# A change to a kernel

A Trainium2 kernel in raw Bass. Each change is traced through the code before it is run; then its result is given, and at the end why.

## The inputs

From the reference program:

~~~python
kernel_name = 'mk_conv_preact_d1_conv_nchw256_40c0e1'
_drawn_inputs = setup_inputs
def setup_inputs(seed: int = 0):
    np.random.seed(seed)
    _w = jnp.asarray
    def _rec_inputs():
        import jax
        import jax.numpy as jnp
        _gk = jax.random.key(seed)
        x = -0.0003929 + 0.9999 * jax.random.normal(jax.random.fold_in(_gk, 1), (4, 256, 256, 64), jnp.float32)
        return x
    x = _rec_inputs()
    def _L0_conv_setup():
        import jax, jax.numpy as jnp
        import numpy as np
        from jax import lax
        def _dct_mat(N):
            n = np.arange(N)
            k = np.arange(N)[:, None]
            return jnp.asarray(2.0 * np.cos(np.pi * (2 * n + 1) * k / (2 * N)), jnp.float32)
        def _idct_mat(N):
            n = np.arange(N)[:, None]
            k = np.arange(N)
            w = np.ones(N)
            w[0] = 0.5
            return jnp.asarray(w * np.cos(np.pi * (2 * n + 1) * k / (2 * N)) / N, jnp.float32)
        def _l2norm(x, eps=1e-12):
            n = jnp.sqrt(jnp.sum(x * x, axis=-1, keepdims=True))
            return x / jnp.maximum(n, eps)
        key = jax.random.key(seed)
        ks = jax.random.split(key, 10)
        B, H, W, C = (4, 256, 256, 64)
        heads, dim_head = (4, 16)
        hd = heads * dim_head
        s = 0.05
        return {'x_input': jax.random.normal(ks[0], (B, H, W, C), jnp.float32), 'Wq': jax.random.normal(ks[1], (C, hd), jnp.float32) * s, 'Wk': jax.random.normal(ks[2], (C, hd), jnp.float32) * s, 'Wv': jax.random.normal(ks[3], (C, hd), jnp.float32) * s, 'rescale': jnp.ones((heads, 1, 1), jnp.float32), 'proj_w': jax.random.normal(ks[4], (hd, C), jnp.float32) * s, 'proj_b': jnp.zeros((C,), jnp.float32), 'c1a_w': jax.random.normal(ks[5], (C, C, 1, 1), jnp.float32) * s, 'c1b_w': jax.random.normal(ks[6], (C, 1, 3, 3), jnp.float32) * s, 'c2_w': jax.random.normal(ks[7], (C, C, 1, 1), jnp.float32) * s, 'coef_emb': jax.random.uniform(ks[8], (H, W), jnp.float32)}
    _L0_conv_all = _L0_conv_setup()
    _L0_conv_in = {k: v for k, v in _L0_conv_all.items() if k in ('Wq', 'Wk', 'Wv', 'rescale', 'proj_w', 'proj_b', 'c1a_w', 'c1b_w', 'c2_w', 'coef_emb', )}
    del _L0_conv_all
    return {
        "x": x,
        "L0_conv_Wq": _L0_conv_in["Wq"],
        "L0_conv_Wk": _L0_conv_in["Wk"],
        "L0_conv_Wv": _L0_conv_in["Wv"],
        "L0_conv_rescale": _L0_conv_in["rescale"],
        "L0_conv_proj_w": _L0_conv_in["proj_w"],
        "L0_conv_proj_b": _L0_conv_in["proj_b"],
        "L0_conv_c1a_w": _L0_conv_in["c1a_w"],
        "L0_conv_c1b_w": _L0_conv_in["c1b_w"],
        "L0_conv_c2_w": _L0_conv_in["c2_w"],
        "L0_conv_coef_emb": _L0_conv_in["coef_emb"],
    }
def setup_inputs(seed=0):
    import zlib
    import numpy as np
    out = dict(_drawn_inputs(seed))
    spreads = {'L0_conv_rescale': (1.0, 0.6), 'L0_conv_proj_b': (0.0, 0.8)}
    factors = {'L0_conv_Wq': 8.0,
     'L0_conv_Wk': 8.0,
     'L0_conv_Wv': 6.187,
     'L0_conv_proj_w': 6.238,
     'L0_conv_c1a_w': 8.0,
     'L0_conv_c1b_w': 8.0}
    for name, (base, spread) in spreads.items():
        noise = np.random.default_rng([zlib.crc32(name.encode()), seed]).standard_normal(out[name].shape)
        drawn = base * np.exp(spread * noise) if base else spread * noise
        out[name] = jnp.asarray(drawn.astype(out[name].dtype))
    for name, factor in factors.items():
        out[name] = (out[name] * factor).astype(out[name].dtype)
    return out
~~~

## The kernel

This version passes the check below. Parts that the changes do not touch are left out, as marked.

~~~python
from contextlib import ExitStack
import concourse.bass as bass
from concourse import mybir
F32 = mybir.dt.float32
ALU = mybir.AluOpType
ACT = mybir.ActivationFunctionType
AX = mybir.AxisListType
P = 128
B, H, W, C = 4, 256, 256, 64
GROUP_ROWS = 8
K = 8
HEADS, DH = 4, 16
BANK = 512
HW = W // 2
COLS = HW * C
QUARTERS = 4
QCOLS = COLS // QUARTERS
TILES = QCOLS // BANK
BATCH = 2
F_TILES = 2 * TILES
XN_CREDIT = 4 * TILES * QUARTERS
LEFT_BANKS, RIGHT_BANKS = 2, 4
STRIPS = H // 2 // K
ROWS = K + 2
NB = W // K
T2 = NB // 2
TAPS = 9
PE_TAPS = 2
DVE_TAPS = TAPS - PE_TAPS
ACT_ORDER = ([("dct", j) for j in range(5)] + [("c1", j) for j in range(5)] + [("qk", j) for j in range(8)]
             + [("v", j) for j in range(4)] + [("t", j) for j in range(4)] + [("idct", j) for j in range(4)]
             + [("c2", j) for j in range(3)] + [("u", j) for j in range(4)] + [("c2", 3), ("none", 0)])
DVE_ORDER = ([("norm", 0), ("s", 0), ("rk", 0), ("s", 1), ("rk", 1)] + [("low", j) for j in range(4)])
ACT_TILES, DVE_TILES = len(ACT_ORDER), len(DVE_ORDER)
ACT_BANKS, DVE_BANKS, CONV_BANKS = 3, 3, 2
ACT_IDX = {name: i for i, name in enumerate(ACT_ORDER)}
DVE_IDX = {name: i for i, name in enumerate(DVE_ORDER)}
LAST = STRIPS * B
ACT_CREDIT = ACT_TILES - 4
assert ACT_TILES % ACT_BANKS == 0 and DVE_TILES % DVE_BANKS == 0
WT = 8
I_STEPS = HW // WT // 2
def forward_phase(nc, x, y_dram, dct, group_avg, psum):
    with ExitStack() as ctx:
        def sb(name, shape):
            return ctx.enter_context(nc.sbuf_tensor("f_" + name, shape, F32))
        def sem(name):
            return ctx.enter_context(nc.semaphore("f_" + name))
# ... lines 49 to 65 left out
        zeroed = sem("zeroed")
# ... lines 67 to 102 left out
            def _(pool):
                with pool.Fori(0, B) as b:
                    for q in range(QUARTERS):
                        pool.wait_ge(xn_ready, b * XN_CREDIT + (q + 1) * 4 * TILES)
                        for k in range(2):
                            pool.dma_start(x_sb[:, k, :, q * QCOLS:(q + 1) * QCOLS],
                                           x_view[b, :, k, :, q * QCOLS:(q + 1) * QCOLS]).then_inc(x_loaded[q], 16)
# ... lines 110 to 170 left out
                        def normalise(t):
                            act.wait_ge(right_full, (b * QUARTERS + q) * F_TILES + 2 * t + 2)
                            for g in range(2):
                                for k in range(2):
                                    nc.scalar.activation(
                                        xn[:, t % 2, g, k, :], x_sb[:, k, g, bass.ds(q * QCOLS + t * BANK, BANK)],
                                        ACT.Identity, bias=shift[:, k:k + 1], scale=rstd[:, k:k + 1]
                                    ).then_inc(xn_ready, 1)
# ... lines 179 to 212 left out
def mix_phase(nc, y_dram, z_dram, w, psum):
    with ExitStack() as ctx:
        def sb(name, shape):
            return ctx.enter_context(nc.sbuf_tensor("m_" + name, shape, F32))
        def sem(name):
            return ctx.enter_context(nc.semaphore("m_" + name))
# ... lines 219 to 223 left out
        eye32 = sb("eye32", [P, 32])
# ... lines 225 to 232 left out
        rescale = sb("rescale", [P, 1])
        coef = sb("coef", [P, K, W])
        one_minus = sb("one_minus", [P, K, W])
        y_st = sb("y_st", [P, 2, ROWS, 2, C])
        xd = sb("xd", [P, NB, K * K])
        xh = sb("xh", [P, 2, W])
        h1 = sb("h1", [P, ROWS, W + 2])
        xc = sb("xc", [P, K, W])
        base = sb("base", [P, K, W])
        hi = sb("hi", [P, K, W])
        qk = sb("qk", [P, T2, 2, P])
        sq = sb("sq", [P, T2, 2, P])
        norm = sb("norm", [P, 2, 2 * T2])
        rnorm = sb("rnorm", [P, 2, 2 * T2])
        rq = sb("rq", [P, 2 * T2])
        diag_rk = sb("diag_rk", [P, 2 * T2, 32])
# ... lines 249 to 259 left out
        zeroed = sem("zeroed")
# ... lines 261 to 265 left out
        act_full = sem("act_full")
        act_emptied = sem("act_emptied")
# ... lines 268 to 270 left out
        rnorm_ready = sem("rnorm_ready")
        rq_ready = sem("rq_ready")
        diag_ready = sem("diag_ready")
# ... lines 274 to 280 left out
        xc_ready = sem("xc_ready")
        base_step = sem("base_step")
        hi_step = sem("hi_step")
        conv_full = sem("conv_full")
        tap_step = sem("tap_step")
        conv_emptied = sem("conv_emptied")
        normed = sem("normed")
        z_ready = sem("z_ready")
        z_stored = sem("z_stored")
        def before(order, rnd, name):
            skipped = 0
            if isinstance(rnd, int):
                skipped = ACT_IDX["t", 0]
            return rnd * len(order) + order[name] - skipped
        def bank_of(order, rnd, name):
            n = before(order, rnd, name) if isinstance(rnd, int) else order[name]
            return psum[:, n % ACT_BANKS if order is ACT_IDX else ACT_BANKS + n % DVE_BANKS, :]
        def conv_bank(i):
            return psum[:, ACT_BANKS + DVE_BANKS + i % CONV_BANKS, :]
        def act_bank(rnd, *name):
            return bank_of(ACT_IDX, rnd, name)
        def dve_bank(rnd, *name):
            return bank_of(DVE_IDX, rnd, name)
        def act_filled(rnd, *name):
            return before(ACT_IDX, rnd, name) + ACT_CREDIT + 1
        def dve_filled(rnd, *name):
            return before(DVE_IDX, rnd, name) + 1
        def act_has(rnd, *name):
            return before(ACT_IDX, rnd, name) + ACT_BANKS + 1
        def dve_has(rnd, *name):
            return before(DVE_IDX, rnd, name) + DVE_BANKS + 1
        def rows_view(t, r0, n):
            return t[:].rearrange("p w (r k) -> p r w k", k=K)[:, r0:r0 + n]
        with nc.Block() as block:
            @block.sync
            def _(sp):
# ... lines 317 to 338 left out
                with sp.Fori(0, STRIPS) as s:
                    load_y(s, 0)
                    sp.wait_ge(dve_emptied, s * B * DVE_TILES + DVE_BANKS)
                    sp.wait_ge(zeroed, 1)
                    for half in range(2):
                        sp.dma_start(coef[half * C:(half + 1) * C],
# ... lines 345 to 349 left out
            def _(pool):
                nc.gpsimd.memset(wts[:], 0.0).then_inc(zeroed, 1)
                nc.gpsimd.memset(attn[:], 0.0).then_inc(zeroed, 1)
                nc.gpsimd.memset(ap[:], 0.0).then_inc(zeroed, 1)
                nc.gpsimd.memset(h1[:], 0.0).then_inc(zeroed, 1)
                nc.gpsimd.memset(spare[:], 0.0).then_inc(zeroed, 1)
                nc.gpsimd.memset(one[:], 1.0).then_inc(zeroed, 1)
                nc.gpsimd.memset(hi[:], 0.0).then_inc(hi_step, 1)
                nc.gpsimd.memset(base[:, 0, 0:1], 0.0).then_inc(base_step, 1)
                nc.gpsimd.memset(z[:], 0.0).then_inc(zeroed, 1)
                nc.gpsimd.memset(out[:, 0, 0, 0, 0:1], 0.0).then_inc(z_stored, 1)
                pool.wait_ge(consts_loaded, 7 * 16)
                pool.wait_ge(weights_loaded, 24 * 16)
                pool.wait_ge(zeroed, 7)
                with pool.Fori(0, STRIPS) as s:
                    pool.wait_ge(coef_loaded, s * 32 + 32)
                    nc.gpsimd.tensor_tensor(one_minus[:].rearrange("p r w -> p (r w)"),
                                            one[:].to_broadcast([P, K * W]), coef[:].rearrange("p r w -> p (r w)"),
                                            ALU.subtract).then_inc(one_minus_ready, 1)
                    with pool.Fori(0, B) as b:
                        it = pool.snap(s * B + b)
                        def x_conv(i):
                            pool.wait_ge(conv_emptied, it * 4 + CONV_BANKS + i + 1)
                            part = xc[:, 2 * i:2 * i + 2, :].rearrange("p r (w k) -> p r w k", k=K)
                            nc.gpsimd.tensor_tensor(part, part, rows_view(xd, 2 * i, 2), ALU.add
                                                    ).then_inc(xc_ready, 1)
                        def x_base(i):
                            rows = slice(2 * i, 2 * i + 2)
                            pool.wait_ge(xc_ready, it * 4 + i + 1)
                            nc.gpsimd.tensor_tensor(base[:, rows], xc[:, rows], one_minus[:, rows], ALU.mult
                                                    ).then_inc(base_step, 1)
                            pool.wait_ge(base_step, it * 8 + 2 * i + 2)
                            part = base[:, rows, :].rearrange("p r (w k) -> p r w k", k=K)
                            nc.gpsimd.tensor_tensor(part, part, rows_view(xd, 2 * i, 2), ALU.add
                                                    ).then_inc(base_step, 1)
                        def x_high(i):
                            rows = slice(2 * i, 2 * i + 2)
                            pool.wait_ge(act_emptied, act_has(it, "c2", i))
                            nc.gpsimd.tensor_tensor(hi[:, rows], hi[:, rows], one_minus[:, rows], ALU.mult
                                                    ).then_inc(hi_step, 1)
                            pool.wait_ge(base_step, it * 8 + 2 * i + 3)
                            pool.wait_ge(hi_step, it * 8 + 2 * i + 2)
                            nc.gpsimd.tensor_tensor(hi[:, rows], hi[:, rows], base[:, rows], ALU.add
                                                    ).then_inc(hi_step, 1)
                        for i in range(3):
                            x_conv(i)
                            x_base(i)
                        pool.wait_ge(rnorm_ready, it + 1)
                        nc.gpsimd.tensor_tensor(diag_rk[:], rnorm[:, 1, :].unsqueeze(2).to_broadcast([P, 2 * T2, 32]),
                                                eye32[:].unsqueeze(1).to_broadcast([P, 2 * T2, 32]), ALU.mult
                                                ).then_inc(diag_ready, 1)
                        nc.gpsimd.tensor_scalar(rq[:], rnorm[:, 0, :], rescale[:, 0:1], None, ALU.mult
                                                ).then_inc(rq_ready, 1)
                        x_conv(3)
                        x_base(3)
                        for i in range(4):
                            x_high(i)
            @block.scalar
            def _(act):
                act.wait_ge(zeroed, 7)
                nc.scalar.activation(row_sum[:], spare[:], ACT.Identity).then_inc(act_emptied, ACT_BANKS)
                nc.scalar.activation(row_inv[:], spare[:], ACT.Identity).then_inc(act_full, ACT_CREDIT)
                nc.scalar.activation(row_max[:], spare[:], ACT.Identity).then_inc(conv_emptied, CONV_BANKS)
                z_view = z_dram.rearrange("b q n (g r) c -> b q n g (r c)", g=2)
                def empty(rnd, out_ap, in_ap, func, *name, count=1):
                    act.wait_ge(act_full, act_filled(rnd, *name))
                    nc.scalar.activation(out_ap, in_ap, func).then_inc(act_emptied, count)
                def two_rows(bank):
                    return bank.rearrange("p (r w) -> p r w", r=2)
                def transposed(rnd):
                    for j in range(4):
                        empty(rnd, zt[:, j % 2, 4 * (j // 2):4 * (j // 2) + 4].rearrange("p r c -> p (r c)"),
                              act_bank(rnd, "t", j), ACT.Identity, "t", j)
                def inverse(rnd, tiles):
                    if 0 in tiles:
                        act.wait_ge(z_stored, rnd * 32 + 1)
                    for j in tiles:
                        rows = slice(4 * (j // 2), 4 * (j // 2) + 4)
                        empty(rnd, out[:, j % 2, :, rows, :].rearrange("p g r c -> p r g c"),
                              act_bank(rnd, "idct", j).rearrange("p (r g c) -> p r g c", r=4, g=2),
                              ACT.Identity, "idct", j)
                def store(rnd, b, s):
                    act.wait_ge(act_emptied, act_has(rnd, "idct", 3))
                    for q in range(2):
                        act.dma_start(z_view[b, q, :, :, bass.ds(s * K * C, K * C)],
                                      out[:, q].rearrange("p g r c -> p g (r c)")).then_inc(z_stored, 16)
                with act.Fori(0, LAST) as it:
                    act.wait_ge(base_step, it * 8 + 1)
                    empty(it, xh[:], two_rows(act_bank(it, "dct", 0)), ACT.Identity, "dct", 0)
                    for j in range(4):
                        empty(it, rows_view(xd, 2 * j, 2),
                              act_bank(it, "dct", j + 1).rearrange("p (r w k) -> p r w k", r=2, k=K),
                              ACT.Identity, "dct", j + 1)
                    empty(it, h1[:, 0:ROWS:ROWS - 1, 1:W + 1], two_rows(act_bank(it, "c1", 0)), ACT.Gelu, "c1", 0)
# ... lines 444 to 446 left out
                    def q_and_k(j):
                        act.wait_ge(act_full, act_filled(it, "qk", j))
                        pairs = slice(2 * j, 2 * j + 2)
                        nc.scalar.activation(qk[:, pairs].rearrange("p a b c -> p (a b c)"), act_bank(it, "qk", j),
                                             ACT.Identity)
                        nc.scalar.activation(sq[:, pairs].rearrange("p a b c -> p (a b c)"), act_bank(it, "qk", j),
                                             ACT.Square).then_inc(act_emptied, 1)
                    def conv(i):
                        act.wait_ge(tap_step, it * 4 * DVE_TAPS + DVE_TAPS * (i + 1))
                        nc.scalar.activation(xc[:, 2 * i:2 * i + 2], two_rows(conv_bank(i)), ACT.Gelu
                                             ).then_inc(conv_emptied, 1)
                    def softmax_exp(b):
                        act.wait_ge(shifted, it * 2 + b + 1)
                        part = logits[:, b * T2:(b + 1) * T2]
                        nc.scalar.activation(part, part, ACT.Exp).then_inc(exp_ready, 1)
                    def c2(j):
                        empty(it, hi[:, 2 * j:2 * j + 2], two_rows(act_bank(it, "c2", j)), ACT.Gelu, "c2", j,
                              count=2 if j == 3 else 1)
                    for j in range(4):
                        q_and_k(j)
                    conv(0)
# ... lines 468 to 470 left out
                    conv(2)
                    act.wait_ge(dve_emptied, dve_has(it, "norm", 0))
                    nc.scalar.activation(norm[:], norm[:], ACT.Sqrt).then_inc(rooted, 1)
                    for j in range(4):
                        empty(it, v[:, 8 * j:8 * j + 8].rearrange("p w k -> p (w k)"), act_bank(it, "v", j),
                              ACT.Identity, "v", j)
                    conv(3)
                    softmax_exp(0)
                    transposed(it)
                    inverse(it, (0, 1))
                    softmax_exp(1)
                    inverse(it, (2, 3))
                    c2(0)
                    c2(1)
                    c2(2)
                    for j in range(4):
                        act.wait_ge(act_full, act_filled(it, "u", j))
                        for half in range(2):
                            r = slice(half * C, (half + 1) * C)
                            last = nc.scalar.activation(ap[r, 8 * j:8 * j + 8, r],
                                                        act_bank(it, "u", j)[r].rearrange("p (n c) -> p n c", n=8),
                                                        ACT.Identity)
                        last.then_inc(act_emptied, 1)
                    c2(3)
                    prev = (it + (LAST - 1)) % LAST
                    store(it, prev % B, prev // B)
                transposed(LAST)
                inverse(LAST, range(4))
                store(LAST, B - 1, STRIPS - 1)
                act.wait_ge(z_stored, (LAST + 1) * 32 + 1)
            @block.vector
            def _(dve):
                dve.wait_ge(consts_loaded, 7 * 16)
                dve.wait_ge(weights_loaded, 24 * 16)
                for t in range(TAPS):
                    nc.vector.tensor_scalar(taps[:, t, :], ident[:], tap_w[:, t:t + 1], None, ALU.mult
                                            ).then_inc(taps_ready, 1)
                nc.vector.memset(rnorm[:], 0.0).then_inc(dve_emptied, DVE_BANKS)
                def full(rnd, *name):
                    dve.wait_ge(dve_full, dve_filled(rnd, *name))
                def finish_z(rnd):
                    for r in range(2):
                        rows = slice(4 * r, 4 * r + 4)
                        dve.wait_ge(hi_step, rnd * 8 + 1)
                        nc.vector.tensor_tensor(z[:, rows], z[:, rows], hi[:, rows], ALU.add).then_inc(z_ready, 1)
                with dve.Fori(0, LAST) as it:
                    def add_taps(i):
                        bank = conv_bank(i).rearrange("p (r w) -> p r w", r=2)
                        dve.wait_ge(conv_full, it * 4 + i + 1)
                        for n in range(DVE_TAPS):
                            dr, dw = (PE_TAPS + n) // 3, (PE_TAPS + n) % 3
                            if n:
                                dve.wait_ge(tap_step, it * 4 * DVE_TAPS + DVE_TAPS * i + n)
                            nc.vector.scalar_tensor_tensor(out=bank, in0=h1[:, 2 * i + dr:2 * i + dr + 2, dw:dw + W],
                                                           scalar=tap_w[:, PE_TAPS + n:PE_TAPS + n + 1], in1=bank,
                                                           op0=ALU.mult, op1=ALU.add).then_inc(tap_step, 1)
                    def make_logits(b):
                        blocks = slice(b * T2, (b + 1) * T2)
                        part = logits[:, blocks]
                        full(it, "s", b)
                        nc.vector.tensor_tensor(part, dve_bank(it, "s", b).rearrange("p (t e) -> p t e", e=32),
                                                rq[:, blocks].unsqueeze(2).to_broadcast([P, T2, 32]), ALU.mult
                                                ).then_inc(dve_emptied, 1)
                        full(it, "rk", b)
                        dve.wait_ge(dve_emptied, dve_has(it, "s", b))
                        nc.vector.tensor_tensor(part, dve_bank(it, "rk", b).rearrange("p (t e) -> p t e", e=32),
                                                part, ALU.mult).then_inc(dve_emptied, 1)
                        dve.wait_ge(dve_emptied, dve_has(it, "rk", b))
                        nc.vector.tensor_tensor(part, part, head_mask[:].unsqueeze(1).to_broadcast([P, T2, 32]),
                                                ALU.add).then_inc(masked, 1)
                        dve.wait_ge(masked, it * 2 + b + 1)
                        nc.vector.tensor_reduce(row_max[:, blocks], part, AX.X, ALU.max).then_inc(max_ready, 1)
                        dve.wait_ge(max_ready, it * 2 + b + 1)
                        nc.vector.tensor_tensor(part, part, row_max[:, blocks].unsqueeze(2).to_broadcast([P, T2, 32]),
                                                ALU.subtract).then_inc(shifted, 1)
                    def normalise(b):
                        blocks = slice(b * T2, (b + 1) * T2)
                        part = logits[:, blocks]
                        count = it * 2 + b + 1
                        dve.wait_ge(exp_ready, count)
                        nc.vector.tensor_reduce(row_sum[:, blocks], part, AX.X, ALU.add).then_inc(sum_ready, 1)
                        dve.wait_ge(sum_ready, count)
                        nc.vector.reciprocal(row_inv[:, blocks], row_sum[:, blocks]).then_inc(inv_ready, 1)
                        dve.wait_ge(inv_ready, count)
                        nc.vector.tensor_tensor(part, part, row_inv[:, blocks].unsqueeze(2).to_broadcast([P, T2, 32]),
                                                ALU.mult).then_inc(normed, 1)
                        dve.wait_ge(normed, count)
                        for j in range(4):
                            r = slice(32 * j, 32 * j + 32)
                            nc.vector.tensor_copy(attn[r, blocks, r], logits[r, blocks]).then_inc(attn_ready, 1)
                    dve.wait_ge(act_emptied, act_has(it, "c1", 4))
                    add_taps(0)
                    finish_z(it)
# ... lines 564 to 566 left out
                    nc.vector.tensor_scalar(norm[:].rearrange("p a b -> p (a b)"), dve_bank(it, "norm", 0)[:, 0:64],
                                            1e-24, None, ALU.max).then_inc(dve_emptied, 1)
                    dve.wait_ge(rooted, it + 1)
                    nc.vector.reciprocal(rnorm[:].rearrange("p a b -> p (a b)"), norm[:].rearrange("p a b -> p (a b)")
                                         ).then_inc(rnorm_ready, 1)
                    add_taps(3)
                    dve.wait_ge(rq_ready, it + 1)
                    make_logits(0)
                    make_logits(1)
                    normalise(0)
                    normalise(1)
                    for q in range(4):
                        part = slice(64 * q, 64 * q + 64)
                        full(it, "low", q)
                        nc.vector.scalar_tensor_tensor(out=z[:, :, part],
                                                       in0=dve_bank(it, "low", q).rearrange("p (r w) -> p r w", r=K),
                                                       scalar=bias[:, 0:1], in1=coef[:, :, part],
                                                       op0=ALU.add, op1=ALU.mult).then_inc(dve_emptied, 1)
                    dve.wait_ge(dve_emptied, dve_has(it, "low", 3))
                finish_z(LAST)
            @block.tensor
            def _(pe):
                pe.wait_ge(consts_loaded, 7 * 16)
                pe.wait_ge(weights_loaded, 24 * 16)
                pe.wait_ge(taps_ready, TAPS)
                pe.wait_ge(zeroed, 7)
                c1a_w, c2_w, v_w = (wts[:, i, :] for i in range(3))
                proj_w = proj[:]
                qk_w = wts[:, 3:5, :].rearrange("p a b -> p (a b)")
                def act_tile(rnd, *name):
                    pe.wait_ge(act_emptied, before(ACT_IDX, rnd, name) + 1)
                    return act_bank(rnd, *name)
                def dve_tile(rnd, *name):
                    pe.wait_ge(dve_emptied, before(DVE_IDX, rnd, name) + 1)
                    return dve_bank(rnd, *name)
                def transpose_z(rnd):
                    for j in range(4):
                        pe.wait_ge(z_ready, rnd * 2 + j // 2 + 1)
                        bank = act_tile(rnd, "t", j)
                        for r in range(4):
                            last = nc.tensor.transpose(bank[:, r * P:(r + 1) * P],
                                                       z[:, 4 * (j // 2) + r, j % 2:W:2], ident[:])
                        last.then_inc(act_full, 1)
                def inverse_dct(rnd):
                    for j in range(4):
                        rows = slice(4 * (j // 2), 4 * (j // 2) + 4)
                        pe.wait_ge(act_emptied, act_has(rnd, "t", j))
                        nc.tensor.matmul(act_tile(rnd, "idct", j), idct_w[:, j % 2, :],
                                         zt[:, j % 2, rows].rearrange("p r c -> p (r c)"),
                                         start=True, stop=True).then_inc(act_full, 1)
                with pe.Fori(0, LAST) as it:
                    def conv(i):
                        pe.wait_ge(conv_emptied, it * 4 + i + 1)
                        bank = conv_bank(i)
                        for t in range(PE_TAPS):
                            dr, dw = t // 3, t % 3
                            last = nc.tensor.matmul(bank, taps[:, t, :], h1[:, 2 * i + dr:2 * i + dr + 2, dw:dw + W],
                                                    start=(t == 0), stop=(t == PE_TAPS - 1))
                        last.then_inc(conv_full, 1)
                    def c2(i):
                        pe.wait_ge(xc_ready, it * 4 + i + 1)
                        nc.tensor.matmul(act_tile(it, "c2", i), c2_w, xc[:, 2 * i:2 * i + 2, :],
                                         start=True, stop=True).then_inc(act_full, 2 if i == 3 else 1)
                    pe.wait_ge(y_loaded, it * 64 + 64)
                    for j in range(5):
                        bank = act_tile(it, "dct", j)
                        for n, row in enumerate((0, ROWS - 1) if j == 0 else (2 * j - 1, 2 * j)):
                            for q in range(2):
                                last = nc.tensor.matmul(bank[:, n * W + q:(n + 1) * W:2],
                                                        y_st[:, q, row].rearrange("p g c -> p (g c)"), dct_w[:, q, :],
                                                        start=True, stop=True)
                        last.then_inc(act_full, 1)
                    for j in range(5):
                        pe.wait_ge(act_emptied, act_has(it, "dct", j))
                        nc.tensor.matmul(act_tile(it, "c1", j), c1a_w, xh[:] if j == 0 else rows_view(xd, 2 * j - 2, 2),
                                         start=True, stop=True).then_inc(act_full, 1)
                    def q_and_k(j):
                        bank = act_tile(it, "qk", j)
                        for t in range(2):
                            pair = 2 * j + t
                            last = nc.tensor.matmul(bank[:, t * 256:(t + 1) * 256],
                                                    xd[:, 2 * pair:2 * pair + 2].rearrange("p w k -> p (w k)"), qk_w,
                                                    start=True, stop=True)
                        last.then_inc(act_full, 1)
                    def norms(j):
                        pe.wait_ge(act_emptied, act_has(it, "qk", j))
                        for t in (2 * j, 2 * j + 1):
                            for q in range(2):
                                last = nc.tensor.matmul(norm_bank[:, q, :, t], sq[:, t, q, :], block_ones[:],
                                                        start=True, stop=True)
                        return last
                    def values(j):
                        nc.tensor.matmul(act_tile(it, "v", j), v_w, xd[:, 8 * j:8 * j + 8].rearrange("p w k -> p (w k)"),
                                         start=True, stop=True).then_inc(act_full, 1)
                    def scores(b):
                        pos = slice(64 * b, 64 * b + 64)
                        for t in range(T2):
                            for g in range(4):
                                ch = slice(32 * g, 32 * g + 32)
                                last = nc.tensor.matmul(s_banks[b][ch, 32 * t:32 * t + 32], qk[pos, t, 0, ch],
                                                        qk[pos, t, 1, ch], start=True, stop=True)
                        last.then_inc(dve_full, 1)
                    def k_norms(b):
                        nc.tensor.matmul(dve_tile(it, "rk", b), ones32[:],
                                         diag_rk[:, b * T2:(b + 1) * T2].rearrange("p t e -> p (t e)"),
                                         start=True, stop=True).then_inc(dve_full, 1)
                    pe.wait_ge(act_emptied, act_has(it, "c1", 4))
                    conv(0)
                    for j in range(4):
# ... lines 676 to 686 left out
                    norms(6)
                    values(2)
                    norms(7).then_inc(dve_full, 1)
                    values(3)
                    s_banks = [dve_tile(it, "s", b) for b in range(2)]
                    conv(3)
                    scores(0)
                    pe.wait_ge(diag_ready, it + 1)
                    k_norms(0)
                    scores(1)
                    k_norms(1)
                    transpose_z(it)
                    inverse_dct(it)
                    for i in range(3):
                        c2(i)
                    for j in range(4):
                        pe.wait_ge(attn_ready, it * 8 + 4 * (j // 2) + 4)
                        bank = act_tile(it, "u", j)
                        for n in range(8):
                            last = nc.tensor.matmul(bank[:, n * C:(n + 1) * C], attn[:, 8 * j + n, :], proj_w,
                                                    start=True, stop=True)
                        last.then_inc(act_full, 1)
                    c2(3)
                    pe.wait_ge(act_emptied, act_has(it, "u", 3))
                    for q in range(4):
                        bank = dve_tile(it, "low", q).rearrange("p (r w) -> p r w", r=K)
                        for n in range(8):
                            wb = 8 * q + n
                            last = nc.tensor.matmul(bank[:, :, n * K:(n + 1) * K], ap[:, (wb % 2) * T2 + wb // 2, :],
                                                    v[:, wb, :], start=True, stop=True)
                        last.then_inc(dve_full, 1)
                transpose_z(LAST)
                inverse_dct(LAST)
def inverse_phase(nc, x, z_dram, idct, out, psum):
    with ExitStack() as ctx:
        def sb(name, shape):
            return ctx.enter_context(nc.sbuf_tensor("i_" + name, shape, F32))
        def sem(name):
            return ctx.enter_context(nc.semaphore("i_" + name))
# ... lines 726 to 757 left out
            def _(pe):
                pe.wait_ge(consts_loaded, 16)
                with pe.Fori(0, B * I_STEPS) as it:
                    for slot in range(2):
                        pe.wait_ge(z_loaded[slot], it * 64 + 64)
                        for m in range(2):
                            n = 2 * slot + m
                            pe.wait_ge(psum_used, it * 4 + n + 1)
                            for q in range(2):
                                for k in range(2):
                                    last = nc.tensor.matmul(psum[:, 2 * n + q, :], idct_h[:, k, m * P:(m + 1) * P],
                                                            z_sb[:, slot, k, q, :], start=(k == 0), stop=(k == 1))
                            last.then_inc(psum_full, 1)
# ... lines 771 to 791 left out
            def _(act):
                with act.Fori(0, B) as b:
                    with act.Fori(0, I_STEPS) as i:
                        for slot in range(2):
                            act.wait_ge(psum_used, (b * I_STEPS + i) * 4 + 2 * slot + 6)
                            for k in range(2):
                                act.dma_start(out_view[b, :, k, :, bass.ds((i * 2 + slot) * WT * C, WT * C)],
                                              o_sb[:, slot, k]).then_inc(stored[slot], 16)
                for slot in range(2):
                    act.wait_ge(stored[slot], B * I_STEPS * 32 + 1)
def build(nc, args, out):
    y_dram = nc.dram_tensor("y_dram", (B, H + 2, 2, HW, C), F32, kind="Internal").ap()
    z_dram = nc.dram_tensor("z_dram", (B, 2, HW, H, C), F32, kind="Internal").ap()
    with nc.psum_tensor("psum", [P, 8, BANK], F32) as psum:
        forward_phase(nc, args["x"], y_dram, args["dct"], args["group_avg"], psum)
        mix_phase(nc, y_dram, z_dram, args, psum)
        inverse_phase(nc, args["x"], z_dram, args["idct"], out, psum)
# ... lines 809 to 814 left out
    dct = np.ascontiguousarray((2.0 * cos).T).astype(np.float32)
# ... lines 816 to 829 left out
def kernel(x, L0_conv_Wq, L0_conv_Wk, L0_conv_Wv, L0_conv_rescale, L0_conv_proj_w, L0_conv_proj_b,
# ... lines 831 to 834 left out
    def mirror(a):
        a = np.asarray(a).reshape(B, H, 2, HW, C)
        return np.stack([a[:, :, 0], a[:, :, 1, ::-1]], axis=2)
# ... lines 838 to 846 left out
    args = {name: nc.dram_tensor(name, a.shape, mybir.dt.from_np(a.dtype), kind="ExternalInput").ap()
            for name, a in arrays.items()}
    out = nc.dram_tensor("result", (B, H, 2, HW, C), F32, kind="ExternalOutput").ap()
# ... lines 850 to 853 left out
~~~

## The check

Each version is built for the chip and then run in the instruction-level simulator with its race detector on. The run must end, and the outputs must be finite and agree with the reference within bounds. A version can fail by a data race, a semaphore race, a deadlock, NaN or inf, wrong values, a read of memory that it has not written, or a refusal by the build. The simulator fills memory that was never written with NaN and refuses most reads of bytes that still belong to an earlier tile.

## Change 1, to the kernel above

~~~diff
--- before.py
+++ after.py
@@ -27,16 +27,16 @@
 TAPS = 9
 PE_TAPS = 2
 DVE_TAPS = TAPS - PE_TAPS
-ACT_ORDER = ([("dct", j) for j in range(5)] + [("c1", j) for j in range(5)] + [("qk", j) for j in range(8)]
+ACT_ORDER = ([("c2", 3)] + [("dct", j) for j in range(5)] + [("c1", j) for j in range(5)] + [("qk", j) for j in range(8)]
              + [("v", j) for j in range(4)] + [("t", j) for j in range(4)] + [("idct", j) for j in range(4)]
-             + [("c2", j) for j in range(3)] + [("u", j) for j in range(4)] + [("c2", 3), ("none", 0)])
+             + [("c2", j) for j in range(3)] + [("u", j) for j in range(4)] + [("none", 0)])
 DVE_ORDER = ([("norm", 0), ("s", 0), ("rk", 0), ("s", 1), ("rk", 1)] + [("low", j) for j in range(4)])
 ACT_TILES, DVE_TILES = len(ACT_ORDER), len(DVE_ORDER)
 ACT_BANKS, DVE_BANKS, CONV_BANKS = 3, 3, 2
 ACT_IDX = {name: i for i, name in enumerate(ACT_ORDER)}
 DVE_IDX = {name: i for i, name in enumerate(DVE_ORDER)}
 LAST = STRIPS * B
-ACT_CREDIT = ACT_TILES - 4
+ACT_CREDIT = ACT_TILES - 5
 assert ACT_TILES % ACT_BANKS == 0 and DVE_TILES % DVE_BANKS == 0
 WT = 8
 I_STEPS = HW // WT // 2
@@ -289,8 +289,8 @@
         z_stored = sem("z_stored")
         def before(order, rnd, name):
             skipped = 0
-            if isinstance(rnd, int):
-                skipped = ACT_IDX["t", 0]
+            if isinstance(rnd, int) and name != ("c2", 3):
+                skipped = ACT_IDX["t", 0] - 1
             return rnd * len(order) + order[name] - skipped
         def bank_of(order, rnd, name):
             n = before(order, rnd, name) if isinstance(rnd, int) else order[name]
@@ -355,58 +355,63 @@
                 nc.gpsimd.memset(spare[:], 0.0).then_inc(zeroed, 1)
                 nc.gpsimd.memset(one[:], 1.0).then_inc(zeroed, 1)
                 nc.gpsimd.memset(hi[:], 0.0).then_inc(hi_step, 1)
-                nc.gpsimd.memset(base[:, 0, 0:1], 0.0).then_inc(base_step, 1)
+                nc.gpsimd.memset(base[:], 0.0).then_inc(base_step, 9)
+                nc.gpsimd.memset(xc[:], 0.0).then_inc(xc_ready, 4)
+                nc.gpsimd.memset(one_minus[:], 0.0).then_inc(zeroed, 1)
                 nc.gpsimd.memset(z[:], 0.0).then_inc(zeroed, 1)
                 nc.gpsimd.memset(out[:, 0, 0, 0, 0:1], 0.0).then_inc(z_stored, 1)
                 pool.wait_ge(consts_loaded, 7 * 16)
                 pool.wait_ge(weights_loaded, 24 * 16)
-                pool.wait_ge(zeroed, 7)
+                pool.wait_ge(zeroed, 8)
+                def x_conv(it, i):
+                    pool.wait_ge(conv_emptied, it * 4 + CONV_BANKS + i + 1)
+                    part = xc[:, 2 * i:2 * i + 2, :].rearrange("p r (w k) -> p r w k", k=K)
+                    nc.gpsimd.tensor_tensor(part, part, rows_view(xd, 2 * i, 2), ALU.add).then_inc(xc_ready, 1)
+                    rows = slice(2 * i, 2 * i + 2)
+                    pool.wait_ge(xc_ready, it * 4 + 4 + i + 1)
+                    nc.gpsimd.tensor_tensor(base[:, rows], xc[:, rows], one_minus[:, rows], ALU.mult
+                                            ).then_inc(base_step, 1)
+                    pool.wait_ge(base_step, it * 8 + 8 + 2 * i + 2)
+                    part = base[:, rows, :].rearrange("p r (w k) -> p r w k", k=K)
+                    nc.gpsimd.tensor_tensor(part, part, rows_view(xd, 2 * i, 2), ALU.add).then_inc(base_step, 1)
+                def x_high(rnd, i):
+                    rows = slice(2 * i, 2 * i + 2)
+                    pool.wait_ge(act_emptied, act_has(rnd, "c2", i))
+                    nc.gpsimd.tensor_tensor(hi[:, rows], hi[:, rows], one_minus[:, rows], ALU.mult
+                                            ).then_inc(hi_step, 1)
+                    pool.wait_ge(base_step, rnd * 8 + (9 if i == 3 else 8 + 2 * i + 3))
+                    pool.wait_ge(hi_step, rnd * 8 + (2 if i == 3 else 2 * i + 4))
+                    nc.gpsimd.tensor_tensor(hi[:, rows], hi[:, rows], base[:, rows], ALU.add
+                                            ).then_inc(hi_step, 1)
+                def strip(it):
+                    x_conv(it, 0)
+                    x_conv(it, 1)
+                    pool.wait_ge(rnorm_ready, it + 1)
+                    nc.gpsimd.tensor_tensor(diag_rk[:], rnorm[:, 1, :].unsqueeze(2).to_broadcast([P, 2 * T2, 32]),
+                                            eye32[:].unsqueeze(1).to_broadcast([P, 2 * T2, 32]), ALU.mult
+                                            ).then_inc(diag_ready, 1)
+                    nc.gpsimd.tensor_scalar(rq[:], rnorm[:, 0, :], rescale[:, 0:1], None, ALU.mult
+                                            ).then_inc(rq_ready, 1)
+                    x_conv(it, 2)
+                    for i in range(3):
+                        x_high(it, i)
+                    x_conv(it, 3)
                 with pool.Fori(0, STRIPS) as s:
+                    first = pool.snap(s * B)
+                    x_high(first, 3)
                     pool.wait_ge(coef_loaded, s * 32 + 32)
                     nc.gpsimd.tensor_tensor(one_minus[:].rearrange("p r w -> p (r w)"),
                                             one[:].to_broadcast([P, K * W]), coef[:].rearrange("p r w -> p (r w)"),
                                             ALU.subtract).then_inc(one_minus_ready, 1)
-                    with pool.Fori(0, B) as b:
+                    strip(first)
+                    with pool.Fori(1, B) as b:
                         it = pool.snap(s * B + b)
-                        def x_conv(i):
-                            pool.wait_ge(conv_emptied, it * 4 + CONV_BANKS + i + 1)
-                            part = xc[:, 2 * i:2 * i + 2, :].rearrange("p r (w k) -> p r w k", k=K)
-                            nc.gpsimd.tensor_tensor(part, part, rows_view(xd, 2 * i, 2), ALU.add
-                                                    ).then_inc(xc_ready, 1)
-                        def x_base(i):
-                            rows = slice(2 * i, 2 * i + 2)
-                            pool.wait_ge(xc_ready, it * 4 + i + 1)
-                            nc.gpsimd.tensor_tensor(base[:, rows], xc[:, rows], one_minus[:, rows], ALU.mult
-                                                    ).then_inc(base_step, 1)
-                            pool.wait_ge(base_step, it * 8 + 2 * i + 2)
-                            part = base[:, rows, :].rearrange("p r (w k) -> p r w k", k=K)
-                            nc.gpsimd.tensor_tensor(part, part, rows_view(xd, 2 * i, 2), ALU.add
-                                                    ).then_inc(base_step, 1)
-                        def x_high(i):
-                            rows = slice(2 * i, 2 * i + 2)
-                            pool.wait_ge(act_emptied, act_has(it, "c2", i))
-                            nc.gpsimd.tensor_tensor(hi[:, rows], hi[:, rows], one_minus[:, rows], ALU.mult
-                                                    ).then_inc(hi_step, 1)
-                            pool.wait_ge(base_step, it * 8 + 2 * i + 3)
-                            pool.wait_ge(hi_step, it * 8 + 2 * i + 2)
-                            nc.gpsimd.tensor_tensor(hi[:, rows], hi[:, rows], base[:, rows], ALU.add
-                                                    ).then_inc(hi_step, 1)
-                        for i in range(3):
-                            x_conv(i)
-                            x_base(i)
-                        pool.wait_ge(rnorm_ready, it + 1)
-                        nc.gpsimd.tensor_tensor(diag_rk[:], rnorm[:, 1, :].unsqueeze(2).to_broadcast([P, 2 * T2, 32]),
-                                                eye32[:].unsqueeze(1).to_broadcast([P, 2 * T2, 32]), ALU.mult
-                                                ).then_inc(diag_ready, 1)
-                        nc.gpsimd.tensor_scalar(rq[:], rnorm[:, 0, :], rescale[:, 0:1], None, ALU.mult
-                                                ).then_inc(rq_ready, 1)
-                        x_conv(3)
-                        x_base(3)
-                        for i in range(4):
-                            x_high(i)
+                        x_high(it, 3)
+                        strip(it)
+                x_high(LAST, 3)
             @block.scalar
             def _(act):
-                act.wait_ge(zeroed, 7)
+                act.wait_ge(zeroed, 8)
                 nc.scalar.activation(row_sum[:], spare[:], ACT.Identity).then_inc(act_emptied, ACT_BANKS)
                 nc.scalar.activation(row_inv[:], spare[:], ACT.Identity).then_inc(act_full, ACT_CREDIT)
                 nc.scalar.activation(row_max[:], spare[:], ACT.Identity).then_inc(conv_emptied, CONV_BANKS)
@@ -433,10 +438,13 @@
                     for q in range(2):
                         act.dma_start(z_view[b, q, :, :, bass.ds(s * K * C, K * C)],
                                       out[:, q].rearrange("p g r c -> p g (r c)")).then_inc(z_stored, 16)
+                def c2(rnd, j):
+                    empty(rnd, hi[:, 2 * j:2 * j + 2], two_rows(act_bank(rnd, "c2", j)), ACT.Gelu, "c2", j)
                 with act.Fori(0, LAST) as it:
-                    act.wait_ge(base_step, it * 8 + 1)
+                    c2(it, 3)
                     empty(it, xh[:], two_rows(act_bank(it, "dct", 0)), ACT.Identity, "dct", 0)
                     for j in range(4):
+                        act.wait_ge(base_step, it * 8 + 2 * j + 3)
                         empty(it, rows_view(xd, 2 * j, 2),
                               act_bank(it, "dct", j + 1).rearrange("p (r w k) -> p r w k", r=2, k=K),
                               ACT.Identity, "dct", j + 1)
@@ -459,9 +467,6 @@
                         act.wait_ge(shifted, it * 2 + b + 1)
                         part = logits[:, b * T2:(b + 1) * T2]
                         nc.scalar.activation(part, part, ACT.Exp).then_inc(exp_ready, 1)
-                    def c2(j):
-                        empty(it, hi[:, 2 * j:2 * j + 2], two_rows(act_bank(it, "c2", j)), ACT.Gelu, "c2", j,
-                              count=2 if j == 3 else 1)
                     for j in range(4):
                         q_and_k(j)
                     conv(0)
@@ -474,15 +479,13 @@
                     for j in range(4):
                         empty(it, v[:, 8 * j:8 * j + 8].rearrange("p w k -> p (w k)"), act_bank(it, "v", j),
                               ACT.Identity, "v", j)
-                    conv(3)
                     softmax_exp(0)
                     transposed(it)
                     inverse(it, (0, 1))
                     softmax_exp(1)
                     inverse(it, (2, 3))
-                    c2(0)
-                    c2(1)
-                    c2(2)
+                    for j in range(3):
+                        c2(it, j)
                     for j in range(4):
                         act.wait_ge(act_full, act_filled(it, "u", j))
                         for half in range(2):
@@ -490,10 +493,11 @@
                             last = nc.scalar.activation(ap[r, 8 * j:8 * j + 8, r],
                                                         act_bank(it, "u", j)[r].rearrange("p (n c) -> p n c", n=8),
                                                         ACT.Identity)
-                        last.then_inc(act_emptied, 1)
-                    c2(3)
+                        last.then_inc(act_emptied, 2 if j == 3 else 1)
+                    conv(3)
                     prev = (it + (LAST - 1)) % LAST
                     store(it, prev % B, prev // B)
+                c2(LAST, 3)
                 transposed(LAST)
                 inverse(LAST, range(4))
                 store(LAST, B - 1, STRIPS - 1)
@@ -511,7 +515,7 @@
                 def finish_z(rnd):
                     for r in range(2):
                         rows = slice(4 * r, 4 * r + 4)
-                        dve.wait_ge(hi_step, rnd * 8 + 1)
+                        dve.wait_ge(hi_step, rnd * 8 + 3)
                         nc.vector.tensor_tensor(z[:, rows], z[:, rows], hi[:, rows], ALU.add).then_inc(z_ready, 1)
                 with dve.Fori(0, LAST) as it:
                     def add_taps(i):
@@ -569,12 +573,12 @@
                     dve.wait_ge(rooted, it + 1)
                     nc.vector.reciprocal(rnorm[:].rearrange("p a b -> p (a b)"), norm[:].rearrange("p a b -> p (a b)")
                                          ).then_inc(rnorm_ready, 1)
-                    add_taps(3)
                     dve.wait_ge(rq_ready, it + 1)
                     make_logits(0)
                     make_logits(1)
                     normalise(0)
                     normalise(1)
+                    add_taps(3)
                     for q in range(4):
                         part = slice(64 * q, 64 * q + 64)
                         full(it, "low", q)
@@ -589,7 +593,7 @@
                 pe.wait_ge(consts_loaded, 7 * 16)
                 pe.wait_ge(weights_loaded, 24 * 16)
                 pe.wait_ge(taps_ready, TAPS)
-                pe.wait_ge(zeroed, 7)
+                pe.wait_ge(zeroed, 8)
                 c1a_w, c2_w, v_w = (wts[:, i, :] for i in range(3))
                 proj_w = proj[:]
                 qk_w = wts[:, 3:5, :].rearrange("p a b -> p (a b)")
@@ -614,6 +618,10 @@
                         nc.tensor.matmul(act_tile(rnd, "idct", j), idct_w[:, j % 2, :],
                                          zt[:, j % 2, rows].rearrange("p r c -> p (r c)"),
                                          start=True, stop=True).then_inc(act_full, 1)
+                def c2(rnd, i):
+                    pe.wait_ge(xc_ready, rnd * 4 + 4 + (0 if i == 3 else i + 1))
+                    nc.tensor.matmul(act_tile(rnd, "c2", i), c2_w, xc[:, 2 * i:2 * i + 2, :],
+                                     start=True, stop=True).then_inc(act_full, 1)
                 with pe.Fori(0, LAST) as it:
                     def conv(i):
                         pe.wait_ge(conv_emptied, it * 4 + i + 1)
@@ -623,11 +631,8 @@
                             last = nc.tensor.matmul(bank, taps[:, t, :], h1[:, 2 * i + dr:2 * i + dr + 2, dw:dw + W],
                                                     start=(t == 0), stop=(t == PE_TAPS - 1))
                         last.then_inc(conv_full, 1)
-                    def c2(i):
-                        pe.wait_ge(xc_ready, it * 4 + i + 1)
-                        nc.tensor.matmul(act_tile(it, "c2", i), c2_w, xc[:, 2 * i:2 * i + 2, :],
-                                         start=True, stop=True).then_inc(act_full, 2 if i == 3 else 1)
                     pe.wait_ge(y_loaded, it * 64 + 64)
+                    c2(it, 3)
                     for j in range(5):
                         bank = act_tile(it, "dct", j)
                         for n, row in enumerate((0, ROWS - 1) if j == 0 else (2 * j - 1, 2 * j)):
@@ -687,26 +692,26 @@
                     norms(6)
                     values(2)
                     norms(7).then_inc(dve_full, 1)
+                    s_banks = [dve_tile(it, "s", 0)]
                     values(3)
-                    s_banks = [dve_tile(it, "s", b) for b in range(2)]
-                    conv(3)
                     scores(0)
                     pe.wait_ge(diag_ready, it + 1)
+                    s_banks.append(dve_tile(it, "s", 1))
                     k_norms(0)
                     scores(1)
                     k_norms(1)
+                    conv(3)
                     transpose_z(it)
                     inverse_dct(it)
                     for i in range(3):
-                        c2(i)
+                        c2(it, i)
                     for j in range(4):
                         pe.wait_ge(attn_ready, it * 8 + 4 * (j // 2) + 4)
                         bank = act_tile(it, "u", j)
                         for n in range(8):
                             last = nc.tensor.matmul(bank[:, n * C:(n + 1) * C], attn[:, 8 * j + n, :], proj_w,
                                                     start=True, stop=True)
-                        last.then_inc(act_full, 1)
-                    c2(3)
+                        last.then_inc(act_full, 2 if j == 3 else 1)
                     pe.wait_ge(act_emptied, act_has(it, "u", 3))
                     for q in range(4):
                         bank = dve_tile(it, "low", q).rearrange("p (r w) -> p r w", r=K)
@@ -715,6 +720,7 @@
                             last = nc.tensor.matmul(bank[:, :, n * K:(n + 1) * K], ap[:, (wb % 2) * T2 + wb // 2, :],
                                                     v[:, wb, :], start=True, stop=True)
                         last.then_inc(dve_full, 1)
+                c2(LAST, 3)
                 transpose_z(LAST)
                 inverse_dct(LAST)
 def inverse_phase(nc, x, z_dram, idct, out, psum):
~~~

### Trace

1. Hunks in order.
 - Constants: `("c2", 3)` moves to the head of `ACT_ORDER`; `ACT_CREDIT` becomes `ACT_TILES - 5`.
 - `before`: an integer round subtracts `ACT_IDX["t", 0] - 1`, except for `("c2", 3)`.
 - Pool: full memsets of `base` (+9), `xc` (+4) and `one_minus` (`zeroed`, now 8); `x_conv` merged with `x_base`; `x_high(.,3)` moves to the next round's start, plus one at `LAST`.
 - ACT: `c2(it,3)` first, a `base_step` wait per `xd` part, `conv(3)` after `u`, +2 on `u3`, a tail `c2(LAST,3)`.
 - DVE: `finish_z` threshold `rnd * 8 + 3`; `add_taps(3)` after `normalise(1)`.
 - PE: `zeroed` 8, `c2(it,3)` after `y_loaded`, second `s` tile requested later, `conv(3)` after `k_norms(1)`, +2 on `u3`, a tail `c2`.

2. Tile indices. New order: c2_3 0, dct 1-5, c1 6-10, qk 11-18, v 19-22, t 23-26, idct 27-30, c2 31-33, u 34-37, none 38. The total is 39, still divisible by 3. Banks are therefore index mod 3 in every round. In the tail, c2_3 is 39L+0, t is 39L+23-22 = 39L+1 to +4, and idct is +5 to +8. This is contiguous, and both engines use the same `act_bank`.

3. Does `act_full` count correctly? The start is 34. Round 0 c2_3 makes 35, and ACT waits 0+34+1 = 35. Before u3 the count is 34+37 = 71; the wait is 37+35 = 72; the +2 then makes 73 = 34+39. Round 1 c2_3 waits 39+35 = 74, the next increment. The tail follows the same formula.

4. Does `act_emptied` count correctly? The start is 3. Tile n waits n+1, which is the emptying of n-3. Round 1 c2_3 (n=39) waits 40, emptied by u2 (index 36, bank 0): 3+37 = 40. dct0 waits 41, which u3 supplies with its +2 (42). dct1 waits 42 and its bank 2 last held u1. The tail t1 waits 39L+3 = 3+39L. The tail store waits 39L+8+4 = 39L+12, reached by idct3. Closed.

5. Is `y_st` still protected? `load_y` is left out. What the printed constants show: the dct tiles of round it-1 used to finish at 39(it-1)+35+5 = 39it+1, and now finish at 39(it-1)+34+6 = 39it+1. The changed credit leaves that value untouched. `c2(it,3)` sits behind `pe.wait_ge(y_loaded, ...)`, so it adds no early count ahead of the load.

6. Start-up data. `xc` is zeroed with +4, and `c2(0,3)` waits `xc_ready` 4. The bank is zero, so Gelu gives 0 in `hi[:, 6:8]`. `x_high(0,3)` waits `act_emptied` 0+3+1 = 4 (met by c2_3), `base_step` 9 (the memset) and `hi_step` 2 (1+1). It reads `one_minus`, zeroed before the pool's `zeroed` 8. The eight `zeroed` increments are wts, attn, ap, h1, spare, one, one_minus, z. Hi, base and xc memsets precede the z memset on Pool. The Trainium skill says on GPSIMD that each core takes the next instruction after its own share and completion needs all eight, so completion of the z memset covers the earlier ones. ACT's first writes to `hi` and `xc` follow its wait for 8.

7. Pool counters in a round. `base_step` starts a round at 8it+9. `x_conv(i)` makes 8it+10+2i, which equals its wait `it * 8 + 8 + 2 * i + 2`, then 8it+11+2i, which equals the `x_high(i)` wait. The end is 8(it+1)+9, which equals the wait of `x_high(it+1,3)`. `hi_step` starts at 8it+1; part 3 raises it to +2 (its wait), then +3; parts 0, 1, 2 wait 4, 6, 8 after their first op; the end is +9. `xc_ready` waits 4it+4+i+1 follow each add. All three are incremented by Pool alone.

8. Can `one_minus` be replaced too early? At a strip boundary `x_high(first,3)` comes before the recompute. Its multiply is complete by the `hi_step` wait. Rows 6-7 of the previous strip therefore use the old coefficients. The recompute is followed by the first xc add, whose `xc_ready` wait comes before the base multiply. Every core works on its own partitions. Closed.

9. Is `xd` overwritten under Pool? ACT waits `it * 8 + 2 * j + 3` before part j. The count after `x_conv(it-1,j)` is 8(it-1)+9+2j+2 = 8it+2j+3, exact. In round 0 the waits are 3, 5, 7, 9 against 9. The j=3 wait also covers Pool's last reads of all `xc` parts before ACT's new `conv` writes. PE's read of `xc[:, 6:8]` is done once ACT passes c2_3.

10. `hi` and `z`. `finish_z(it)` waits 8it+3, so it sees parts 0-2 of round it-1 and the new part 3. ACT writes parts 0-2 only after tile c2 is full, which PE issues after the transposes that waited on `z_ready`. The write of part 3 in round it+1 is later still. `finish_z(LAST)` waits 8L+3, supplied by `x_high(LAST,3)`.

11. Moved convolution. `conv(3)` on PE waits `conv_emptied` 4it+4, from `conv(1)`. DVE `add_taps(3)` still comes after `add_taps(2)`, so `tap_step` keeps its order. ACT `conv(3)` waits for all 7 taps before the next round's writes to `h1`. PE's read of `h1` is covered through `conv_full`. In the next round `conv(1)` waits for this emptying.

12. DVE tiles: norm 0, s0 1, rk0 2, s1 3, rk1 4. s0 waits 9it+2, from the previous low 2. s1 shares norm's bank and waits 9it+4, after norm is emptied; `s_banks.append` runs before `scores(1)`. `scores(0)` uses only entry 0.

13. Is there a cycle?
 - PE `k_norms(1)` needs s0 emptied, which needs rk0 and `rq_ready`. Of the `x_conv` calls, Pool has only 0 and 1 ahead of that.
 - DVE `normalise(1)` needs exp 1, which follows ACT's transposes and idct 0, 1. PE reaches these after `conv(3)`, which waits only for `conv(1)`.
 - `c2(it,2)` needs Pool's `x_conv(2)`, before any `x_high`. ACT `conv(3)` needs `add_taps(3)`, after `normalise(1)`, which u2 and u3 also need.
 - Pool `x_conv(3)` then runs, and PE `c2(it+1,3)` follows.
 - At a strip start Pool needs c2_3, which needs `y_loaded`; `load_y(s, 0)` is issued before the coef waits, and those need only earlier low tiles. No cycle appears.
 Left-out lines in the middle of the round are untouched.

14. Legality. The new memsets are on SBUF and no Pool operand is in PSUM. `Fori(1, B)` runs three trips after the peeled one. All sizes stay the same.

15. Weighing. Counts, banks, start-up and tail agree everywhere. The riskiest new access is the late read of `base`, `hi` and `one_minus` rows 6-7 in `x_high(rnd,3)`. It is closed by `pool.wait_ge(act_emptied, act_has(rnd, "c2", i))` and the `base_step` and `hi_step` waits behind it, together with its place before the `one_minus` recompute. The small remaining doubt is the unseen `load_y`. The forecast is a pass.

Verdict before the run: it passes the check (chance of passing: 88 in 100).

### Result

The version passed the check.

## Why change 1 passed

A near version failed with a semaphore race:

~~~text
SemaphoreRace: SP (I-763) waits for semaphore $125 m_act_full >= 1, which can be met by Activation (I-1091) (incremented it to 34) and also by PE (I-1634) (incremented it to 35): on hardware the wait may pass after either.
~~~

From that version to this one:

~~~diff
--- before.py
+++ after.py
@@ -632,6 +632,6 @@
                                                     start=(t == 0), stop=(t == PE_TAPS - 1))
                         last.then_inc(conv_full, 1)
+                    pe.wait_ge(y_loaded, it * 64 + 64)
                     c2(it, 3)
-                    pe.wait_ge(y_loaded, it * 64 + 64)
                     for j in range(5):
                         bank = act_tile(it, "dct", j)
~~~

The easiest place to break was the moved `c2(it, 3)`, now the first matmul of a PE round and a new early increment of `m_act_full`. The passing version keeps `pe.wait_ge(y_loaded, it * 64 + 64)` in front of it.

The near version differs only in that pair's order. There, past the start-up waits before the loop, PE's first `c2` needs just `xc_ready` 4, from a Pool memset, and `act_emptied` 1, from ACT's first activation. Neither depends on SP or on ACT's credit. SP waits for `m_act_full >= 1`, meant for ACT's credit `.then_inc(act_full, ACT_CREDIT)`, which brings the count to 34. PE's increment, to 35, could then also meet that wait. The message names exactly these two.

With the load wait first, PE cannot increment until `y_loaded` reaches 64. The SP wait is in code that is left out, probably `load_y`. It likely precedes the DMAs that raise `y_loaded`, so the chain is SP wait, load, PE increment. In the kernel before the change, PE's first `act_full` increment, on a dct tile, also followed this wait.

The deciding rule lies behind the message: an increment that a wait does not count but that could meet it in place of a counted one must be ordered after that wait or after the increments that the wait counts. In round 0 no earlier PE read of `y_st` exists, and later counts come from PE alone, so harm on a chip looks unlikely, but this was not run.

The trace in hindsight. The forecast was right. Step 5 decided it: `c2(it,3)` behind the `y_loaded` wait "adds no early count ahead of the load", the very order the near version loses. It rested partly on the left-out `load_y`, and step 15 ranked the access to rows 6-7 riskier.

Step 13 is false where it says s0 emptied "needs rk0 and `rq_ready`": `make_logits(0)` empties s0 after `full(it, "s", b)` and `rq_ready` alone. `k_norms(1)` waits 9it+5, which is 9it+3 plus norm and s0. Step 13 is also false where it puts `x_conv(2)` "before any `x_high`": `x_high(it,3)` runs before `strip(it)`, and so before `x_conv(it,2)`; only parts 0-2 come after it. That early part needs the c2_3 tile from the head of the round and no later tile, so the absence of a cycle stands.

The pass settles the doubt about `load_y` for the checker.

To carry over. When a change moves a matmul with a semaphore increment to the front of a loop round, check which wait in front of it orders that increment after another engine's low-threshold wait on the same semaphore, or after the increments which that wait counts, especially in the first round, where a start-up credit from a third engine also counts.
